# Start-up load order, LayerNorm statistics staging, PSUM copy split and unrolled batch turns in a cross-attention + FFN kernel

A Trainium2 kernel in raw Bass, reviewed for correctness before it was run.

## The reference

~~~python
import numpy as np
import jax
import jax.numpy as jnp
def _softmax(x, axis=-1):
    return jax.nn.softmax(x, axis=axis)
def _gelu(x):
    return jax.nn.gelu(x, approximate=True)
def _silu(x):
    return jax.nn.silu(x)
def _sigmoid(x):
    return jax.nn.sigmoid(x)
def _layernorm(x, axis=-1, eps=1e-05):
    m = jnp.mean(x, axis=axis, keepdims=True)
    v = jnp.var(x, axis=axis, keepdims=True)
    return (x - m) / jnp.sqrt(v + eps)
def _scatter_add(tgt, idx, src, axis=0):
    return tgt.at[idx].add(src)
def _segment_sum(src, seg, n):
    return jax.ops.segment_sum(src, seg, n)
kernel_name = 'mk_xattn_ffn_d1_seqx_r4_b34ea5'
def setup_inputs(seed: int=0):
    np.random.seed(seed)
    _w = jnp.asarray
    def _rec_inputs():
        import jax
        import jax.numpy as jnp
        _rk = jax.random.key(seed)
        x = -0.0002928 + 1 * jax.random.normal(jax.random.fold_in(_rk, 1), (8, 256, 256), jnp.float32)
        _lenS = 256 - jax.random.randint(jax.random.fold_in(_rk, 7), (8,), 0, max(1, 256 // 4) + 1, jnp.int32)
        _lenS2 = 77 - jax.random.randint(jax.random.fold_in(_rk, 8), (8,), 0, max(1, 77 // 4) + 1, jnp.int32)
        _ctx_1024P = jax.random.normal(jax.random.fold_in(_rk, 11), (8, 16, 256), jnp.float32)
        _ctx_1024c = jax.random.dirichlet(jax.random.fold_in(_rk, 511), 0.3 * jnp.ones((16,), jnp.float32), (8, 77))
        _ctx_1024t = jnp.einsum('bsk,bkd->bsd', _ctx_1024c, _ctx_1024P)
        _ctx_1024t = _ctx_1024t * jax.lax.rsqrt(jnp.mean(jnp.square(_ctx_1024t)) + 1e-12) * 0.953939
        ctx_1024 = 4.13588e-05 + 0.999923 * (_ctx_1024t + 0.3 * jax.random.normal(jax.random.fold_in(_rk, 611), (8, 77, 256), jnp.float32))
        return (x, ctx_1024)
    x, ctx_1024 = _rec_inputs()
    def _L0_xattn_setup():
        import jax, jax.numpy as jnp
        import numpy as np
        DIM = 256
        NUM_HEADS = 16
        DIM_HEAD = 64
        INNER = NUM_HEADS * DIM_HEAD
        SCALE = DIM_HEAD ** (-0.5)
        def _layernorm(x, gamma, beta, eps=1e-05):
            mu = jnp.mean(x, axis=-1, keepdims=True)
            var = jnp.mean(jnp.square(x - mu), axis=-1, keepdims=True)
            return (x - mu) * jax.lax.rsqrt(var + eps) * gamma + beta
        key = jax.random.key(seed)
        ks = jax.random.split(key, 8)
        B, SQ, SK = (2, 512, 1024)
        x = jax.random.normal(ks[0], (B, SQ, DIM), dtype=jnp.float32)
        context = jax.random.normal(ks[1], (B, SK, DIM), dtype=jnp.float32)
        ln_gamma = jnp.ones((DIM,), jnp.float32)
        ln_beta = jnp.zeros((DIM,), jnp.float32)
        w_q = jax.random.normal(ks[2], (DIM, INNER), dtype=jnp.float32) / np.sqrt(DIM)
        w_kv = jax.random.normal(ks[3], (DIM, 2 * INNER), dtype=jnp.float32) / np.sqrt(DIM)
        w_out = jax.random.normal(ks[4], (INNER, DIM), dtype=jnp.float32) / np.sqrt(INNER)
        b_out = jnp.zeros((DIM,), jnp.float32)
        gate = jnp.array([0.5], jnp.float32)
        return {'x': x, 'context': context, 'ln_gamma': ln_gamma, 'ln_beta': ln_beta, 'w_q': w_q, 'w_kv': w_kv, 'w_out': w_out, 'b_out': b_out, 'gate': gate}
    _L0_xattn_all = _L0_xattn_setup()
    _L0_xattn_in = {k: v for k, v in _L0_xattn_all.items() if k in ('ln_gamma', 'ln_beta', 'w_q', 'w_kv', 'w_out', 'b_out', 'gate')}
    del _L0_xattn_all
    def _L0_ffn_setup():
        import jax, jax.numpy as jnp
        import numpy as np
        DIM = 256
        HIDDEN = 768
        SCALE = 1.0 / 127.0
        def _dequant(w_int, dtype):
            return w_int.astype(dtype) * jnp.asarray(SCALE, dtype)
        key = jax.random.key(seed)
        k_x, k_g, k_u, k_d = jax.random.split(key, 4)
        x = jax.random.normal(k_x, (4, 512, DIM), dtype=jnp.float32)
        w_gate = jax.random.randint(k_g, (HIDDEN, DIM), -127, 128, dtype=jnp.int32)
        w_up = jax.random.randint(k_u, (HIDDEN, DIM), -127, 128, dtype=jnp.int32)
        w_down = jax.random.randint(k_d, (DIM, HIDDEN), -127, 128, dtype=jnp.int32)
        return {'x': x, 'w_gate': w_gate, 'w_up': w_up, 'w_down': w_down}
    _L0_ffn_all = _L0_ffn_setup()
    _L0_ffn_in = {k: v for k, v in _L0_ffn_all.items() if k in ('w_gate', 'w_up', 'w_down')}
    del _L0_ffn_all
    return {'x': x, 'ctx_1024': ctx_1024, 'L0_xattn_ln_gamma': _L0_xattn_in['ln_gamma'], 'L0_xattn_ln_beta': _L0_xattn_in['ln_beta'], 'L0_xattn_w_q': _L0_xattn_in['w_q'], 'L0_xattn_w_kv': _L0_xattn_in['w_kv'], 'L0_xattn_w_out': _L0_xattn_in['w_out'], 'L0_xattn_b_out': _L0_xattn_in['b_out'], 'L0_xattn_gate': _L0_xattn_in['gate'], 'L0_ffn_w_gate': _L0_ffn_in['w_gate'], 'L0_ffn_w_up': _L0_ffn_in['w_up'], 'L0_ffn_w_down': _L0_ffn_in['w_down']}
def reference(x, ctx_1024, L0_xattn_ln_gamma, L0_xattn_ln_beta, L0_xattn_w_q, L0_xattn_w_kv, L0_xattn_w_out, L0_xattn_b_out, L0_xattn_gate, L0_ffn_w_gate, L0_ffn_w_up, L0_ffn_w_down):
    import jax
    import jax.numpy as jnp
    def _L0_xattn_ref(x, context, ln_gamma, ln_beta, w_q, w_kv, w_out, b_out, gate):
        import jax, jax.numpy as jnp
        import numpy as np
        DIM = 256
        NUM_HEADS = 16
        DIM_HEAD = 64
        INNER = NUM_HEADS * DIM_HEAD
        SCALE = DIM_HEAD ** (-0.5)
        def _layernorm(x, gamma, beta, eps=1e-05):
            mu = jnp.mean(x, axis=-1, keepdims=True)
            var = jnp.mean(jnp.square(x - mu), axis=-1, keepdims=True)
            return (x - mu) * jax.lax.rsqrt(var + eps) * gamma + beta
        B, SQ, _ = x.shape
        SK = context.shape[1]
        xn = _layernorm(x, ln_gamma, ln_beta)
        q = (xn @ w_q).reshape(B, SQ, NUM_HEADS, DIM_HEAD)
        kv = context @ w_kv
        k, v = jnp.split(kv, 2, axis=-1)
        k = k.reshape(B, SK, NUM_HEADS, DIM_HEAD)
        v = v.reshape(B, SK, NUM_HEADS, DIM_HEAD)
        scores = jnp.einsum('bqhd,bkhd->bhqk', q * SCALE, k)
        attn = jax.nn.softmax(scores, axis=-1)
        out = jnp.einsum('bhqk,bkhd->bqhd', attn, v).reshape(B, SQ, INNER)
        out = out @ w_out + b_out
        return out * jnp.tanh(gate[0])
    def _L0_ffn_ref(x, w_gate, w_up, w_down):
        import jax, jax.numpy as jnp
        import numpy as np
        DIM = 256
        HIDDEN = 768
        SCALE = 1.0 / 127.0
        def _dequant(w_int, dtype):
            return w_int.astype(dtype) * jnp.asarray(SCALE, dtype)
        wg = _dequant(w_gate, x.dtype)
        wu = _dequant(w_up, x.dtype)
        wd = _dequant(w_down, x.dtype)
        gate = jnp.einsum('bsd,hd->bsh', x, wg)
        up = jnp.einsum('bsd,hd->bsh', x, wu)
        h = jax.nn.silu(gate) * up
        return jnp.einsum('bsh,dh->bsd', h, wd)
    x = x + _L0_xattn_ref(_layernorm(x, axis=-1), ctx_1024, L0_xattn_ln_gamma, L0_xattn_ln_beta, L0_xattn_w_q, L0_xattn_w_kv, L0_xattn_w_out, L0_xattn_b_out, L0_xattn_gate)
    x = x + _L0_ffn_ref(_layernorm(x, axis=-1), L0_ffn_w_gate, L0_ffn_w_up, L0_ffn_w_down)
    return x
_drawn_inputs = setup_inputs
def setup_inputs(seed=0):
    import zlib
    import numpy as np
    out = dict(_drawn_inputs(seed))
    spreads = {'L0_xattn_ln_gamma': (1.0, 0.2),
     'L0_xattn_ln_beta': (0.0, 0.539),
     'L0_xattn_b_out': (0.0, 0.1)}
    factors = {}
    for name, (base, spread) in spreads.items():
        noise = np.random.default_rng([zlib.crc32(name.encode()), seed]).standard_normal(out[name].shape)
        drawn = base * np.exp(spread * noise) if base else spread * noise
        out[name] = jnp.asarray(drawn.astype(out[name].dtype))
    for name, factor in factors.items():
        out[name] = (out[name] * factor).astype(out[name].dtype)
    return out
~~~

## The kernel before

This version passed the check below.

Parts that the change does not touch are left out, as marked.

~~~python
from contextlib import ExitStack
import concourse.bass as bass
from concourse import mybir
F32 = mybir.dt.float32
F32R = mybir.dt.float32r
I32 = mybir.dt.int32
ACT = mybir.ActivationFunctionType
ALU = mybir.AluOpType
AXIS_X = mybir.AxisListType.X
P = 128
BANK = 512
HEADS = 16
EPS = 1e-5
RSQRT_SEED = 0x5F3759DF
HOISTED = 2
PE_ORDER = "S2 T0 S3 T1 X1T V0 XT G0 T2 G1 S0 G2 G3 T3 G4 V1 G5 S1 O0 O1 D0 D1".split()
DVE_ORDER = "M2 LN1 LN Z2 X1 O0 M3 H0 Z3 H1 H2 M0 H3 H4 O1 H5 Z0 M1 R0 Z1 R1 AG Y0 Y1".split()
ACT_ORDER = "Ta C0 C1 E2 X1 O0 X C2 t0 E3 t1 h0 Tb t2 h1 C3 t3 h2 t4 h3 O1 E0 h4 t5 h5 E1".split()
POOL_ORDER = "Ta P2 X B h0 P3 h1 h2 h3 h4 Tb h5 P0 P1 LN".split()
SP_ORDER = "LN RES V OUT".split()
PE_START = "v0 v2 v1 XT v3 v4 v5 FL S0 v6 S1 v7 v8 v9".split()
ACT_START = "Ta X v3 v2 v1 v5 v4 Tb v6 E0 E1 WO".split()
DVE_START = "F0 LN v0 F2 B0 F1 B2 B1 BC BR M0 M1 Z0 v7 v8 v9 Z1".split()
POOL_START = "XS Ta X Tb P0 P1 WO".split()
ACT_TS = "1 3 4 6 7".split()
WARM_UP = (8, 12, 18, 6)
STATS_PER_JOB = 2
EXACT = 4096.0
QUANT = 1.0 / 127.0
def xattn_ffn_kernel(nc, x, ctx_in, ln_gamma, ln_beta, w_q, w_kv, w_out, b_out, gate,
                     w_gate, w_up, w_down, out):
    B, S, D = x.shape
    K = ctx_in.shape[1]
    INNER = w_q.shape[1]
    DH = INNER // HEADS
    HID = w_gate.shape[0]
    DC = D // P
    NT = S // P
    IC = INNER // P
    FC = HID // P
    HK = HEADS * K
    HG = HEADS // 2
    HB = HG // 2
    CR = B * K
    RC = (CR + P - 1) // P
    HALF = B // 2
    HC = HALF * K
    SCALE = DH ** -0.5
    NU = 2 * NT
    GK = HG * K
    BK = HB * K
    Q = NT * P
    WP = 4
    VS = 4
    LN_STEPS = 3 + 12
    X_STEPS = 4 + 12
    assert HB * K <= BANK and DC == 2 and NT == 2 and 2 * DH == P and RC == VS + 1 and K <= P
    x_dram = x.rearrange("b (t p) d -> p b t d", p=P)
    out_dram = out.rearrange("b (t p) d -> p b t d", p=P)
    ctx_rows = ctx_in.rearrange("b k d -> (b k) d")
    v_scratch = nc.dram_tensor("v_scratch", (CR, INNER), F32, kind="Internal").ap()
    whole, weights_in, parts_in, before_loop = ExitStack(), ExitStack(), ExitStack(), ExitStack()
    with whole:
        def sem(name):
            return whole.enter_context(nc.semaphore(name))
        def sb(name, shape, dt=F32, where=whole):
            return where.enter_context(nc.sbuf_tensor(name, shape, dt))
        wo_hi = sb("wo_hi", [P, IC, D], F32R)
        wo_lo = sb("wo_lo", [P, IC, D], F32R)
        wv_hi = wo_hi[:].rearrange("p i d -> p (i d)").rearrange("p (c n) -> p c n", c=DC)
        wv_lo = wo_lo[:].rearrange("p i d -> p (i d)").rearrange("p (c n) -> p c n", c=DC)
        ident = sb("ident", [P, P])
        gamma = sb("gamma", [P, DC])
        beta = sb("beta", [P, DC])
        tgate = sb("tgate", [P, 1])
        bias = sb("bias", [P, D])
        consts = sb("consts", [P, 3, B * NT])
        mean1 = sb("mean1", [P, B * NT])
# ... lines 79 to 82 left out
        inexact = sb("inexact", [1, 1], I32)
        x_ln = sb("x_ln", [P, NT, D])
        x_hat = sb("x_hat", [P, NT, D])
        with weights_in:
# ... lines 87 to 96 left out
        with parts_in:
            ctx_raw = sb("ctx_raw", [P, RC, D], where=parts_in)
            wk_raw = sb("wk_raw", [P, DC, INNER], where=parts_in)
            wk_hi = sb("wk_hi", [P, DC, INNER], F32R, where=parts_in)
            wk_lo = sb("wk_lo", [P, DC, INNER], F32R, where=parts_in)
            wq_raw = sb("wq_raw", [P, DC, INNER], where=parts_in)
        t_all = sb("t_all", [P, DC, B, HK])
        with before_loop:
            wqt_lo = sb("wqt_lo", [P, IC, D], F32R, where=before_loop)
            kt_hi = sb("kt_hi", [P, IC, CR], F32R, where=before_loop)
            kt_lo = sb("kt_lo", [P, IC, CR], F32R, where=before_loop)
            sb("gap", [P, 160 + 2 * IC * D], where=before_loop)
            wg_raw = sb("wg_raw", [P, FC, D], where=before_loop)
            wu_raw = sb("wu_raw", [P, FC, D], where=before_loop)
            wd_raw = sb("wd_raw", [P, DC, HID], where=before_loop)
            ct_hi = sb("ct_hi", [P, DC, CR], F32R, where=before_loop)
            ct_lo = sb("ct_lo", [P, DC, CR], F32R, where=before_loop)
        t_hi = sb("t_hi", [P, DC, HK], F32R)
        t_lo = sb("t_lo", [P, DC, HK], F32R)
# ... lines 116 to 120 left out
        total = sb("total", [P, NU, HG])
        v = sb("v", [K, INNER])
        with ExitStack() as after_t:
            v_out = sb("v_out", [P, VS, INNER], where=after_t)
            wo_raw = sb("wo_raw", [P, IC, D], where=after_t)
        pt = sb("pt", [K, HG, Q])
        o_hi = sb("o_hi", [P, IC, Q], F32R)
        o_lo = sb("o_lo", [P, IC, Q], F32R)
        with ExitStack() as raw_read:
            wu_t = sb("wu_t", [P, DC, HID], where=raw_read)
            wd_t = sb("wd_t", [P, FC, D], where=raw_read)
# ... lines 132 to 135 left out
        x2_lo = sb("x2_lo", [P, DC, Q], F32R)
        with ExitStack() as v_made:
            sb("slot", [P, NT, D], where=v_made)
            wg_t = sb("wg_t", [P, DC, HID], where=v_made)
        stream = sb("stream", [P, 2, NT, D])
        tanh_g = sb("tanh_g", [P, 2, Q])
        hid = sb("hid", [P, 2, Q])
        stats = sb("stats", [P, NT, 6])
        mv = sb("mv", [P, NT, 2])
        var_eps = sb("var_eps", [P, NT])
        half_var = sb("half_var", [P, NT])
        rstd = sb("rstd", [P, NT])
        tmp = sb("tmp", [P, NT])
        spare = sb("spare", [P, 1])
        spare_pool = sb("spare_pool", [P, NT])
        ps = whole.enter_context(nc.psum_tensor("ps", [P, 8, BANK], F32))
        ps_s = ps[:, 0:4, :].rearrange("p (u r) n -> p u r n", u=2)
        ps_p = ps[:, 4:6, :]
        ps_m = ps[:, 6:8, :]
        s_in = {n: sem(f"in_{n}") for n in "ctx wq wv wo wg wu wd small".split()}
        s_wk = [sem(f"in_wk_{i}") for i in range(WP)]
        s_xs = [sem(f"x_for_stats_{i}") for i in range(2)]
        s_vfirst, s_vrest = sem("v_first_rows_stored"), sem("v_other_rows_stored")
        s_ident0, s_ident = sem("ident_zeroed"), sem("ident_ready")
        s_job = sem("job_done")
        s_act, s_dve = sem("job_copied_by_act"), sem("job_copied_by_dve")
        s_wkh, s_wkl = sem("wk_hi_ready"), sem("wk_lo_ready")
        s_wvh, s_wvl = sem("wv_hi_ready"), sem("wv_lo_ready")
        s_woh, s_wol = sem("wo_hi_ready"), sem("wo_lo_ready")
        s_float = [sem(f"{n}_made_float") for n in ("wg", "wu", "wd")]
        s_large = [sem(f"largest_of_{n}") for n in ("wg", "wu", "wd")]
        s_row, s_rows = sem("largest_of_a_partition"), sem("largest_of_partitions_transposed")
        s_flag = sem("inexact_flag_step")
        s_wf = [sem(f"{n}_in_place") for n in ("wg", "wu", "wd")]
        s_tgate, s_bias = sem("tanh_gate_ready"), sem("bias_ready")
        s_stat, s_aggr, s_ln = sem("x_stats_done"), sem("x_aggr_done"), sem("x_norm_step")
        xln_in, xres_in, v_in, y_out = sem("xln_in"), sem("xres_in"), sem("v_in"), sem("y_out")
        scores_done, pt_done, pv_done = sem("scores_done"), sem("pt_done"), sem("pv_done")
        xt_done, x2t_done, gu_done = sem("xt_done"), sem("x2t_done"), sem("gu_done")
# ... lines 175 to 188 left out
        def last_user(b, name):
            at = shared.index(name) - 2
            while at >= 0:
                n, k = shared[at], int(shared[at][1]) if shared[at][1].isdigit() else 0
                if n == "XT" and not (isinstance(b, int) and b >= B - 1):
                    return xn_done, DC * (b + 2)
# ... lines 195 to 198 left out
                if not (isinstance(b, int) and b == 0):
# ... lines 200 to 203 left out
                    if n[0] == "D":
                        return y_done, NT * (b - 1) + k + 1
                at -= 2
            return None
        def wait(eng, s, value):
            if isinstance(value, int) and value <= 0:
                return
            eng.wait_ge(s, value)
        jobs = [("ctx", r) for r in range(RC)]
        for step in "k0 k1 k2 w0 w1 k3 k4 w2 w3 k5 k6 k7".split():
            jobs += [("k" if step[0] == "k" else "wq", int(step[1:]))]
        jobs += [("t", i, n, c) for i in range(IC) for n in range(2) for c in range(DC)]
        first_t, last_t = jobs.index(("t", 0, 0, 0)), len(jobs) - 1
        first_v = len(jobs)
        jobs += [("v", r, n) for r in range(RC) for n in range(2)]
        last_v = len(jobs) - 1
        first_f = len(jobs)
        stand_in = {n: first_f + i for i, n in enumerate(m for m in PE_ORDER if m == "X1T" or m[0] in "GD")}
        copied_at = {"X1" if n == "X1T" else ("H" if n[0] == "G" else "Y") + n[1]: m for n, m in stand_in.items()}
        jobs += [(w, f) for w in ("wg", "wu", "wd") for f in range(FC // 2)]
        other = 6 + 1 - bank["XT"]
        def banks_of(n):
            j = jobs[n]
            if j[0] == "ctx":
                return [j[1]]
            if j[0] == "k":
                at = 2 * ((j[1] + 1) % 3)
                return [at, at + 1]
            if j[0] == "wq":
                return [6 + j[1] % 2]
            if j[0] == "t":
                at = 2 * ((n - first_t) % 4)
                return [at, at + 1]
            if j[0] == "v":
                return [(4, 5, other)[(n - first_v) % 3]]
            return [6 + bank[{m: n for n, m in stand_in.items()}[n]]]
        def job_of(token):
            if token[0] == "v":
                return first_v + int(token[1:])
        act_t = {first_t + i for i in range(4 * IC) if str(i % 8) in ACT_TS}
        both = [n for n in range(first_t)]
        act_jobs = both + sorted(act_t) + [job_of(s) for s in ACT_START if job_of(s) is not None]
        dve_jobs = both + [n for n in range(first_t, first_v) if n not in act_t]
        dve_jobs += [job_of(s) for s in DVE_START if job_of(s) is not None]
        dve_jobs += [copied_at[s] for s in DVE_ORDER if s in copied_at]
        by_act = {n: i + 1 for i, n in enumerate(act_jobs)}
        by_dve = {n: i + 1 for i, n in enumerate(dve_jobs)}
        holder, before = {}, []
        for n in range(len(jobs)):
            before.append(sorted({holder[k] for k in banks_of(n) if k in holder}))
            holder.update({k: n for k in banks_of(n)})
        def evacuated(eng, n):
            if n in by_act:
                eng.wait_ge(s_act, by_act[n])
            if n in by_dve:
                eng.wait_ge(s_dve, by_dve[n])
        turn_parity = [0]
        def residual_of(b, ago=0):
            return stream[:, (turn_parity[0] + ago) % 2]
        def last(b):
            return isinstance(b, int) and b == B
        def gate_up_psum(b, f):
            return ps[:, f, :] if last(b) else ps_m[:, bank[f"G{f}"], :]
        def rows(r):
            return min(P, CR - r * P)
        def psum_of(n):
            j, b = jobs[n], banks_of(n)[0]
            if j[0] == "ctx":
                return ps[:, b, 0:DC * P].rearrange("p (c r) -> p c r", c=DC)[:, :, 0:rows(j[1])]
            if j[0] == "v":
                return ps[0:rows(j[1]), b, :]
            if j[0] == "k":
                return ps[:, b:b + 2, 0:HC]
            if j[0] == "t":
                return ps[:, b:b + 2, 0:HC].rearrange("p e (b k) -> p e b k", k=K)
            return ps[:, b, :].rearrange("p (c r) -> p c r", c=2)
        def target(n):
            j = jobs[n]
            if j[0] == "v":
                return v_out[0:rows(j[1]), j[1] % VS, j[2] * BANK:(j[2] + 1) * BANK]
            if j[0] == "wg":
                return wg_t[:, :, j[1] * 2 * P:(j[1] + 1) * 2 * P]
# ... lines 286 to 291 left out
        def parts(n):
            j = jobs[n]
            if j[0] == "ctx":
                cols = slice(j[1] * P, j[1] * P + rows(j[1]))
                return [(psum_of(n), ct_hi[:, :, cols], ct_lo[:, :, cols])]
            if j[0] == "k":
# ... lines 298 to 312 left out
        def start(order, stages):
            for name in order:
# ... lines 315 to 317 left out
                elif part == "next":
                    fn(0, *args)
                else:
                    stages["job"](job_of(name))
        def batches(eng, order, stages):
            def body(b, now=True, ffn=True, nxt=True, parity=1):
                turn_parity[0] = b % 2 if isinstance(b, int) else parity
                for name in order:
                    part, fn, *args = stages[name]
                    if part == "now" and now:
                        fn(b, *args)
                    if part == "ffn" and ffn:
                        fn(b, *args)
                    if part == "ffn" and not ffn and "fill" in stages:
                        stages["fill"](name)
                    if part == "next" and nxt:
                        fn(b + 1, *args)
            body(0, ffn=False)
            with eng.Fori(0, (B - 2) // 2) as pair:
                body(2 * pair + 1)
                body(2 * pair + 2, parity=0)
            body(B - 1, nxt=False)
            body(B, now=False, nxt=False)
        block = whole.enter_context(nc.Block())
        @block.sync
        def _(sp):
            def weights_in_place(i):
                for f in range(FC // 2):
                    evacuated(sp, first_f + i * FC // 2 + f)
                sp.dma_start((wg, wu, wd)[i][:].bitcast(F32), (wg_t, wu_t, wd_t)[i][:]).then_inc(s_wf[i], 16)
            def load_res(b):
                if isinstance(b, int) and b == 0:
                    sp.wait_ge(s_job, last_v + 1)
                if isinstance(b, int) and b == 1:
                    sp.wait_ge(s_wf[0], 16)
                if not (isinstance(b, int) and b < 2):
                    sp.wait_ge(y_out, 16 * (b - 1))
                sp.dma_start(residual_of(b), x_dram[:, b]).then_inc(xres_in, 16)
            def load_ln(n):
                wait(sp, xhat_done, NT * n)
                sp.dma_start(x_ln[:], x_dram[:, n]).then_inc(xln_in, 16)
            def store(b):
                sp.wait_ge(y_done, NT * b)
                sp.dma_start(out_dram[:, b - 1], residual_of(b, 1)).then_inc(y_out, 16)
            def load_v(n):
                if isinstance(n, int) and n == 1:
                    weights_in_place(0)
                    weights_in_place(1)
                    sp.wait_ge(s_vrest, 16 * (RC - 1))
                wait(sp, pv_done, NU * n)
                sp.dma_start(v[:], v_scratch.rearrange("(b k) n -> b k n", k=K)[n]).then_inc(v_in, 16)
                if isinstance(n, int) and n == 1:
                    weights_in_place(2)
            sp.dma_start(ctx_raw[:, 0:RC - 1, :],
                         ctx_rows[0:(RC - 1) * P, :].rearrange("(r p) d -> p r d", p=P)).then_inc(s_in["ctx"], 16)
            sp.dma_start(ctx_raw[0:rows(RC - 1), RC - 1, :], ctx_rows[(RC - 1) * P:CR, :]).then_inc(s_in["ctx"], 16)
            w_kv_rows = w_kv.rearrange("(c p) n -> p c n", p=P)
            for i in range(WP):
                cols = slice(i * INNER // WP, (i + 1) * INNER // WP)
                sp.dma_start(wk_raw[:, :, cols], w_kv_rows[:, :, cols]).then_inc(s_wk[i], 16)
                if i == 0:
                    sp.dma_start(wq_raw[:], w_q.rearrange("(c p) n -> p c n", p=P)).then_inc(s_in["wq"], 16)
            sp.dma_start(wv_raw[:], w_kv_rows[:, :, INNER:2 * INNER]).then_inc(s_in["wv"], 16)
            for name, raw, w in (("wg", wg_raw, w_gate), ("wu", wu_raw, w_up), ("wd", wd_raw, w_down)):
                sp.dma_start(raw[:].bitcast(I32), w.rearrange("(r p) n -> p r n", p=P)).then_inc(s_in[name], 16)
            for b in range(B - 1, -1, -1):
                if b < B - 2:
                    sp.wait_ge(s_stat, NT * (B - 2 - b))
                sp.dma_start((x_hat if b % 2 else x_ln)[:], x_dram[:, b]).then_inc(xln_in if b == 0 else s_xs[b % 2], 16)
            sp.wait_ge(s_job, last_t + 1)
            sp.dma_start(wo_raw[:], w_out.rearrange("(i p) n -> p i n", p=P)).then_inc(s_in["wo"], 16)
            for r in range(RC):
                for n in range(2):
                    evacuated(sp, first_v + 2 * r + n)
                sp.dma_start(v_scratch[r * P:r * P + rows(r), :],
                             v_out[0:rows(r), r % VS, :]).then_inc(s_vfirst if r == 0 else s_vrest, 16)
                if r == 1:
                    sp.wait_ge(s_vfirst, 16)
                    load_v(0)
            batches(sp, SP_ORDER, {"RES": ("now", load_res), "LN": ("next", load_ln),
                                   "OUT": ("ffn", store), "V": ("next", load_v)})
            sp.wait_ge(y_out, 16 * B)
        @block.tensor
        def _(pe):
            mm = nc.tensor.matmul
            def job(n):
                j = jobs[n]
                kind = j[0]
                for m in before[n]:
# ... lines 407 to 410 left out
                o = psum_of(n)
                if kind == "ctx":
                    m = rows(j[1])
                    for c in range(DC):
                        ins = nc.tensor.transpose(o[:, c, :], ctx_raw[0:m, j[1], c * P:(c + 1) * P], ident[0:m, 0:m])
                if kind == "k":
                    i = j[1]
                    if i == 0:
                        evacuated(pe, RC - 1)
                    if i % (IC // WP) == 0:
                        pe.wait_ge(s_wkl, i // (IC // WP) + 1)
                    ws = slice(i * P, (i + 1) * P)
                    for n2 in range(2):
                        cols = slice(n2 * HC, (n2 + 1) * HC)
                        for c in range(DC):
                            mm(o[:, n2, :], wk_hi[:, c, ws], ct_hi[:, c, cols], start=c == 0, stop=False)
                            mm(o[:, n2, :], wk_hi[:, c, ws], ct_lo[:, c, cols], start=False, stop=False)
                            ins = mm(o[:, n2, :], wk_lo[:, c, ws], ct_hi[:, c, cols], start=False, stop=c == DC - 1)
                if kind == "wq":
                    if j[1] == 0:
                        pe.wait_ge(s_in["wq"], 16)
                    for a in range(2):
                        i = 2 * j[1] + a
                        for c in range(DC):
                            ins = nc.tensor.transpose(o[:, a, c * P:(c + 1) * P],
                                                      wq_raw[:, c, i * P:(i + 1) * P], ident[:])
                if kind == "t":
                    i, half, c = j[1:]
                    if half == 0 and c == 0:
                        evacuated(pe, jobs.index(("k", i)))
                        evacuated(pe, jobs.index(("wq", i // 2)))
                    cols = slice(half * HC, (half + 1) * HC)
                    ws = slice(c * P, (c + 1) * P)
# ... lines 444 to 458 left out
                if kind in ("wg", "wu", "wd"):
# ... lines 460 to 464 left out
                    for a in range(2):
                        for c in range(2):
# ... lines 467 to 470 left out
                            else:
                                raw = wg_raw if kind == "wg" else wu_raw
                                ins = nc.tensor.transpose(o[:, c, a * P:(a + 1) * P],
                                                          raw[:, 2 * j[1] + a, c * P:(c + 1) * P], ident[:])
                ins.then_inc(s_job, 1)
            def warm_up(at, times):
                for _ in range(times):
                    mm(ps[:, at, 0:P], ident[:], ident[:], start=True, stop=True)
# ... lines 479 to 483 left out
            warm_up(7, WARM_UP[0])
            pe.wait_ge(s_in["ctx"], 32)
            for n in range(first_v):
                job(n)
# ... lines 488 to 607 left out
            def project(b, t):
# ... lines 609 to 615 left out
                ts = slice(t * P, (t + 1) * P)
                for i in range(IC):
                    mm(o, o_hi[:, i, ts], wo_hi[:, i, :], start=i == 0, stop=False)
                    mm(o, o_hi[:, i, ts], wo_lo[:, i, :], start=False, stop=False)
                    ins = mm(o, o_lo[:, i, ts], wo_hi[:, i, :], start=False, stop=i == IC - 1)
                ins.then_inc(proj_done, 1)
            def stages_of(general):
                stages = {"X1T": ("ffn", transpose_x1), "XT": ("next", transpose_x)}
                for u in range(NU):
                    stages[f"S{u}"] = ("next" if u < HOISTED else "now", scores, u)
                    stages[f"T{u}"] = ("now", transpose_probs, u // NT, u % NT)
                for t in range(NT):
                    stages[f"V{t}"] = ("now", values, t)
                    stages[f"D{t}"] = ("ffn", down, t, general)
                    stages[f"O{t}"] = ("now", project, t)
                for f in range(FC):
                    stages[f"G{f}"] = ("ffn", gate_up, f, general)
                stages["job"], stages["fill"] = job, lambda name: job(stand_in[name])
                stages["FL"] = ("start", transpose_largest)
                return stages
            start(PE_START, stages_of(False))
            pe.wait_ge(s_flag, 2)
            inexact_here = pe.value_load(inexact[0:1, 0:1])
            with pe.If(inexact_here > 0):
                batches(pe, PE_ORDER, stages_of(True))
            with pe.Else():
                batches(pe, PE_ORDER, stages_of(False))
        @block.scalar
        def _(act):
            act.dma_start(gamma[:], ln_gamma.rearrange("(c p) -> p c", p=P),
                          allow_slow_non_contiguous=True).then_inc(s_in["small"], 16)
            act.dma_start(beta[:], ln_beta.rearrange("(c p) -> p c", p=P),
                          allow_slow_non_contiguous=True).then_inc(s_in["small"], 16)
            act.dma_start(tgate[:], gate.rearrange("(a n) -> a n", a=1).to_broadcast([P, 1])).then_inc(s_in["small"], 16)
            act.dma_start(bias[:], b_out.rearrange("(a n) -> a n", a=1).to_broadcast([P, D])).then_inc(s_in["small"], 16)
            def copy(n):
                act.wait_ge(s_job, n + 1)
                if n < first_t:
                    for part in parts(n):
                        ins = nc.scalar.copy(part[1], part[0])
                    ins.then_inc(s_act, 1)
                else:
                    if jobs[n][0] == "v" and jobs[n][1] == VS:
                        act.wait_ge(s_vfirst, 16)
                    nc.scalar.copy(target(n), psum_of(n)).then_inc(s_act, 1)
            def wk_part(i):
                cols = slice(i * INNER // WP, (i + 1) * INNER // WP)
                act.wait_ge(s_wk[i], 16)
                nc.scalar.copy(wk_hi[:, :, cols], wk_raw[:, :, cols]).then_inc(s_wkh, 1)
            def wout_hi():
                act.wait_ge(s_in["wo"], 16)
                act.wait_ge(s_job, last_v + 1)
                nc.scalar.copy(wo_hi[:], wo_raw[:]).then_inc(s_woh, 1)
            for n in act_jobs:
                if n < first_v:
                    copy(n)
                if jobs[n] == ("ctx", RC - 1):
                    for i in range(WP // 2):
                        wk_part(i)
                if jobs[n][0] == "k" and jobs[n][1] < WP // 2:
                    wk_part(jobs[n][1] + WP // 2)
                if n == first_t - 1:
                    act.wait_ge(s_in["small"], 64)
                    nc.scalar.activation(tgate[:], tgate[:], ACT.Tanh).then_inc(s_tgate, 1)
            def exponentials(b, u):
                act.wait_ge(sub_done, NU * b + u + 1)
                nc.scalar.activation(probs[:, u, :], probs[:, u, :], ACT.Exp, scale=SCALE).then_inc(exp_done, 1)
            def copy_pt(b, g, t):
                for q in range(2):
                    m = 4 * g + 2 * t + q
                    act.wait_ge(pt_done, 8 * b + m + 1)
                    if t == 0 and q == 0:
                        wait(act, pv_done, NU * b + 2 * g)
                        if isinstance(b, int) and b == 0 and g == 0:
                            act.wait_ge(s_vrest, 16 * (RC - 1))
                    nc.scalar.copy(pt[:, q * HB:(q + 1) * HB, t * P:(t + 1) * P],
                                   ps_p[0:K, m % 2, :].rearrange("k (h q) -> k h q", h=HB)).then_inc(pt_copied, 1)
# ... lines 693 to 700 left out
            def split_t(n, g):
                if isinstance(n, int) and n == 0:
                    act.wait_ge(s_job, last_t + 1)
                    act.wait_ge(s_dve, max(by_dve[m] for m in by_dve if m <= last_t))
                    act.wait_ge(s_act, max(by_act[m] for m in by_act if m <= last_t))
                if not (isinstance(n, int) and n == 0):
                    act.wait_ge(scores_done, NU * (n - 1) + NT * (g + 1))
# ... lines 708 to 710 left out
            def affine_x(n):
# ... lines 712 to 715 left out
                for c in range(DC):
                    nc.scalar.activation(xn[:, c, :], ps_m[:, bank["XT"], c * Q:(c + 1) * Q], ACT.Identity,
                                         scale=gamma[:, c:c + 1], bias=beta[:, c:c + 1]).then_inc(xn_done, 1)
                act.wait_ge(xn_done, DC * (n + 1))
                if not (isinstance(n, int) and n == 0):
# ... lines 721 to 748 left out
        def _(pool):
# ... lines 750 to 755 left out
            for i in range(WP):
                cols = slice(i * INNER // WP, (i + 1) * INNER // WP)
                pool.wait_ge(s_wkh, i + 1)
                nc.gpsimd.tensor_tensor(wk_lo[:, :, cols], wk_raw[:, :, cols], wk_hi[:, :, cols].bitcast(F32),
                                        ALU.subtract).then_inc(s_wkl, 1)
            pool.wait_ge(s_in["wv"], 16)
            nc.gpsimd.tensor_copy(wv_hi, wv_raw[:]).then_inc(s_wvh, 1)
            pool.wait_ge(s_wvh, 1)
            nc.gpsimd.tensor_tensor(wv_lo, wv_raw[:], wv_hi.bitcast(F32), ALU.subtract).then_inc(s_wvl, 1)
            steps = [0]
            def step(ins):
# ... lines 767 to 780 left out
            def wout_lo():
                pool.wait_ge(s_woh, 1)
                nc.gpsimd.tensor_tensor(wo_lo[:], wo_raw[:], wo_hi[:].bitcast(F32), ALU.subtract).then_inc(s_wol, 1)
            def normalise(b, u):
                pool.wait_ge(rec_done, NU * b + u + 1)
# ... lines 786 to 815 left out
            def bias_x(b):
                if isinstance(b, int) and b == 0:
                    pool.wait_ge(s_bias, 1)
                pool.wait_ge(xres_in, 16 * (b + 1))
                nc.gpsimd.tensor_tensor(residual_of(b), residual_of(b), bias[:].unsqueeze(1).to_broadcast([P, NT, D]),
                                        ALU.add).then_inc(xres_biased, 1)
            stages = {"Ta": ("next", split_t, 0), "Tb": ("next", split_t, 1), "B": ("now", bias_x),
                      "X": ("next", split_xn), "LN": ("now", norm_scale)}
            for u in range(NU):
                stages[f"P{u}"] = ("next" if u < HOISTED else "now", normalise, u)
            for f in range(FC):
                stages[f"h{f}"] = ("ffn", split_h, f)
            stages["XS"], stages["WO"] = ("start", x_scales), ("start", wout_lo)
            start(POOL_START, stages)
            batches(pool, POOL_ORDER, stages)
        @block.vector
        def _(dve):
            def copy(n):
                dve.wait_ge(s_job, n + 1)
                if n < first_t:
                    dve.wait_ge(s_act, by_act[n])
                    for psum, hi, lo in parts(n):
                        ins = nc.vector.tensor_tensor(lo, psum, hi.bitcast(F32), ALU.subtract)
                    ins.then_inc(s_dve, 1)
                else:
                    if jobs[n][0] == "v" and jobs[n][1] == VS:
                        dve.wait_ge(s_vfirst, 16)
                    nc.vector.tensor_copy(target(n), psum_of(n)).then_inc(s_dve, 1)
            def stat(i):
                b, t = B - 1 - i // NT, i % NT
                if b == 0:
                    dve.wait_ge(xln_in, 16)
                else:
                    dve.wait_ge(s_xs[b % 2], 16 * ((B - b - 1) // 2 + 1))
                if i >= 2:
                    dve.wait_ge(s_aggr, i - 1)
                nc.vector.bn_stats(stats1[:, i % 2, :], (x_hat if b % 2 else x_ln)[:, t, :]).then_inc(s_stat, 1)
                dve.wait_ge(s_stat, i + 1)
                nc.vector.bn_aggr(mv1[:, NT * b + t, :], stats1[:, i % 2, :]).then_inc(s_aggr, 1)
            def to_float(i):
                name, raw = (("wg", wg_raw), ("wu", wu_raw), ("wd", wd_raw))[i]
                dve.wait_ge(s_in[name], 16)
                nc.vector.tensor_copy(raw[:], raw[:].bitcast(I32)).then_inc(s_float[i], 1)
            def largest_weight(i):
                dve.wait_ge(s_float[i], 1)
                raw = (wg_raw, wu_raw, wd_raw)[i]
                nc.vector.tensor_reduce(largest[:, i:i + 1], raw[:].rearrange("p a b -> p (a b)"), AXIS_X, ALU.max,
                                        apply_absolute_value=True).then_inc(s_large[i], 1)
            def largest_of_partition():
                for s in s_large:
                    dve.wait_ge(s, 1)
                nc.vector.reduce_max(largest_row[:], largest[:], AXIS_X).then_inc(s_row, 1)
            def exactness():
                dve.wait_ge(s_rows, 1)
                nc.vector.reduce_max(largest_of_all[:], ps[0:1, 3, 0:P], AXIS_X).then_inc(s_flag, 1)
                dve.wait_ge(s_flag, 1)
                nc.vector.tensor_scalar(inexact[:], largest_of_all[:], EXACT, None, ALU.is_gt).then_inc(s_flag, 1)
            stats_at = 0
            for n in dve_jobs:
                if n < first_v:
                    copy(n)
                if first_t <= n < first_v:
                    for _ in range(STATS_PER_JOB):
                        if stats_at < B * NT:
                            stat(stats_at)
                            stats_at += 1
                if n == first_t - 1:
                    dve.wait_ge(s_tgate, 1)
                    nc.vector.tensor_scalar(bias[:], bias[:], tgate[:, 0:1], None, ALU.mult).then_inc(s_bias, 1)
            def maxima(b, u):
                dve.wait_ge(scores_done, NU * b + u + 1)
                s = ps_s[:, u % 2, :, 0:BK].rearrange("p r (h k) -> p r h k", k=K)
                if not (isinstance(b, int) and b == 0):
                    dve.wait_ge(sub_done, NU * (b - 1) + u + 1)
                nc.vector.reduce_max(top[:, u, :].rearrange("p (r h) -> p r h", r=2), s, AXIS_X).then_inc(max_done, 1)
                dve.wait_ge(max_done, NU * b + u + 1)
                if not (isinstance(b, int) and b == 0):
                    dve.wait_ge(pt_done, 8 * (b - 1) + 2 * (u + 1))
                nc.vector.tensor_tensor(
                    probs[:, u, :].rearrange("p (r h k) -> p r h k", r=2, k=K), s,
                    top[:, u, :].rearrange("p (r h) -> p r h", r=2).unsqueeze(3).to_broadcast([P, 2, HB, K]),
                    ALU.subtract).then_inc(sub_done, 1)
            def sums(b, u):
# ... lines 899 to 930 left out
            def normalise_x(n):
                if isinstance(n, int) and n == 0:
                    dve.wait_ge(s_ln, X_STEPS)
                dve.wait_ge(xln_in, 16 * (n + 1))
                if not (isinstance(n, int) and n == 0):
                    dve.wait_ge(xt_done, n)
# ... lines 937 to 945 left out
            def residual(b, t):
# ... lines 947 to 952 left out
                dve.wait_ge(x1_done, NT * b + t + 1)
                nc.vector.bn_stats(stats[:, t, :], x1).then_inc(stat_done, 1)
            def aggregate(b):
                dve.wait_ge(stat_done, NT * (b + 1))
# ... lines 957 to 1002 left out
_INS = ["x", "ctx_1024", "L0_xattn_ln_gamma", "L0_xattn_ln_beta", "L0_xattn_w_q", "L0_xattn_w_kv",
        "L0_xattn_w_out", "L0_xattn_b_out", "L0_xattn_gate", "L0_ffn_w_gate", "L0_ffn_w_up", "L0_ffn_w_down"]
def kernel(**inputs):
# ... lines 1006 to 1010 left out
    for name in _INS:
        a = np.ascontiguousarray(inputs[name])
        arrays[f"in_{name}"] = a
        args.append(nc.dram_tensor(f"in_{name}", a.shape, mybir.dt.from_np(a.dtype), kind="ExternalInput").ap())
    shape = arrays["in_x"].shape
    args.append(nc.dram_tensor("out", shape, F32, kind="ExternalOutput").ap())
# ... lines 1017 to 1020 left out
~~~

## The change

The change shortens the start-up phase. Key weights and context are loaded first. Six batches of `x` are loaded ahead with no wait, using the still empty `wo_raw` buffer plus `x_hat` and `x_ln` as rooms. The VectorE statistics move into the gaps between the `k`, `wq` and first `t` copies, and the `t` copies are re-divided between ScalarE and VectorE on a period of 16. The small parameters move to the sync queue, `wk_part(0)` runs before the context copies, and the batch loop over pairs becomes straight code.

~~~diff
--- before.py
+++ after.py
@@ -21,11 +21,11 @@
 PE_START = "v0 v2 v1 XT v3 v4 v5 FL S0 v6 S1 v7 v8 v9".split()
 ACT_START = "Ta X v3 v2 v1 v5 v4 Tb v6 E0 E1 WO".split()
 DVE_START = "F0 LN v0 F2 B0 F1 B2 B1 BC BR M0 M1 Z0 v7 v8 v9 Z1".split()
 POOL_START = "XS Ta X Tb P0 P1 WO".split()
-ACT_TS = "1 3 4 6 7".split()
+ACT_TS = "1 3 5 6 8 10 12 13 15".split()
+STATS_AFTER = "k2 w1 k3 k4 k5 k6 t0 t1".split()
 WARM_UP = (8, 12, 18, 6)
-STATS_PER_JOB = 2
 EXACT = 4096.0
 QUANT = 1.0 / 127.0
 def xattn_ffn_kernel(nc, x, ctx_in, ln_gamma, ln_beta, w_q, w_kv, w_out, b_out, gate,
                      w_gate, w_up, w_down, out):
@@ -153,9 +153,9 @@
         ps_p = ps[:, 4:6, :]
         ps_m = ps[:, 6:8, :]
         s_in = {n: sem(f"in_{n}") for n in "ctx wq wv wo wg wu wd small".split()}
         s_wk = [sem(f"in_wk_{i}") for i in range(WP)]
-        s_xs = [sem(f"x_for_stats_{i}") for i in range(2)]
+        s_xs = [sem(f"x_for_stats_{i}") for i in range(5)]
         s_vfirst, s_vrest = sem("v_first_rows_stored"), sem("v_other_rows_stored")
         s_ident0, s_ident = sem("ident_zeroed"), sem("ident_ready")
         s_job = sem("job_done")
         s_act, s_dve = sem("job_copied_by_act"), sem("job_copied_by_dve")
@@ -239,9 +239,9 @@
             return [6 + bank[{m: n for n, m in stand_in.items()}[n]]]
         def job_of(token):
             if token[0] == "v":
                 return first_v + int(token[1:])
-        act_t = {first_t + i for i in range(4 * IC) if str(i % 8) in ACT_TS}
+        act_t = {first_t + i for i in range(4 * IC) if str(i % 16) in ACT_TS}
         both = [n for n in range(first_t)]
         act_jobs = both + sorted(act_t) + [job_of(s) for s in ACT_START if job_of(s) is not None]
         dve_jobs = both + [n for n in range(first_t, first_v) if n not in act_t]
         dve_jobs += [job_of(s) for s in DVE_START if job_of(s) is not None]
@@ -259,8 +259,10 @@
                 eng.wait_ge(s_dve, by_dve[n])
         turn_parity = [0]
         def residual_of(b, ago=0):
             return stream[:, (turn_parity[0] + ago) % 2]
+        x_room = [wo_raw[:, NT * i:NT * (i + 1), :] for i in range(4)] + [x_hat[:], x_ln[:]]
+        room_of = [0, 1, 2, 3, 4, 0, 1, 5]
         def last(b):
             return isinstance(b, int) and b == B
         def gate_up_psum(b, f):
             return ps[:, f, :] if last(b) else ps_m[:, bank[f"G{f}"], :]
@@ -332,11 +334,10 @@
                         stages["fill"](name)
                     if part == "next" and nxt:
                         fn(b + 1, *args)
             body(0, ffn=False)
-            with eng.Fori(0, (B - 2) // 2) as pair:
-                body(2 * pair + 1)
-                body(2 * pair + 2, parity=0)
+            for b in range(1, B - 1):
+                body(b)
             body(B - 1, nxt=False)
             body(B, now=False, nxt=False)
         block = whole.enter_context(nc.Block())
         @block.sync
@@ -367,25 +368,33 @@
                 wait(sp, pv_done, NU * n)
                 sp.dma_start(v[:], v_scratch.rearrange("(b k) n -> b k n", k=K)[n]).then_inc(v_in, 16)
                 if isinstance(n, int) and n == 1:
                     weights_in_place(2)
-            sp.dma_start(ctx_raw[:, 0:RC - 1, :],
-                         ctx_rows[0:(RC - 1) * P, :].rearrange("(r p) d -> p r d", p=P)).then_inc(s_in["ctx"], 16)
-            sp.dma_start(ctx_raw[0:rows(RC - 1), RC - 1, :], ctx_rows[(RC - 1) * P:CR, :]).then_inc(s_in["ctx"], 16)
             w_kv_rows = w_kv.rearrange("(c p) n -> p c n", p=P)
             for i in range(WP):
                 cols = slice(i * INNER // WP, (i + 1) * INNER // WP)
                 sp.dma_start(wk_raw[:, :, cols], w_kv_rows[:, :, cols]).then_inc(s_wk[i], 16)
                 if i == 0:
-                    sp.dma_start(wq_raw[:], w_q.rearrange("(c p) n -> p c n", p=P)).then_inc(s_in["wq"], 16)
-            sp.dma_start(wv_raw[:], w_kv_rows[:, :, INNER:2 * INNER]).then_inc(s_in["wv"], 16)
+                    sp.dma_start(ctx_raw[:, 0:RC - 1, :],
+                                 ctx_rows[0:(RC - 1) * P, :].rearrange("(r p) d -> p r d", p=P)).then_inc(s_in["ctx"], 16)
+                    sp.dma_start(ctx_raw[0:rows(RC - 1), RC - 1, :], ctx_rows[(RC - 1) * P:CR, :]).then_inc(s_in["ctx"], 16)
+            sp.dma_start(wq_raw[:], w_q.rearrange("(c p) n -> p c n", p=P)).then_inc(s_in["wq"], 16)
+            for i in (0, 1, 2, 3, 4, 7, 5, 6):
+                if i == 5:
+                    sp.dma_start(wv_raw[:], w_kv_rows[:, :, INNER:2 * INNER]).then_inc(s_in["wv"], 16)
+                if i in (5, 6):
+                    sp.wait_ge(s_stat, NT * (room_of[i] + 1))
+                sp.dma_start(x_room[room_of[i]], x_dram[:, B - 1 - i]).then_inc(
+                    xln_in if i == B - 1 else s_xs[room_of[i]], 16)
+            sp.dma_start(gamma[:], ln_gamma.rearrange("(c p) -> p c", p=P),
+                          allow_slow_non_contiguous=True).then_inc(s_in["small"], 16)
+            sp.dma_start(beta[:], ln_beta.rearrange("(c p) -> p c", p=P),
+                          allow_slow_non_contiguous=True).then_inc(s_in["small"], 16)
+            sp.dma_start(tgate[:], gate.rearrange("(a n) -> a n", a=1).to_broadcast([P, 1])).then_inc(s_in["small"], 16)
+            sp.dma_start(bias[:], b_out.rearrange("(a n) -> a n", a=1).to_broadcast([P, D])).then_inc(s_in["small"], 16)
             for name, raw, w in (("wg", wg_raw, w_gate), ("wu", wu_raw, w_up), ("wd", wd_raw, w_down)):
                 sp.dma_start(raw[:].bitcast(I32), w.rearrange("(r p) n -> p r n", p=P)).then_inc(s_in[name], 16)
-            for b in range(B - 1, -1, -1):
-                if b < B - 2:
-                    sp.wait_ge(s_stat, NT * (B - 2 - b))
-                sp.dma_start((x_hat if b % 2 else x_ln)[:], x_dram[:, b]).then_inc(xln_in if b == 0 else s_xs[b % 2], 16)
-            sp.wait_ge(s_job, last_t + 1)
+            sp.wait_ge(s_stat, NT * B)
             sp.dma_start(wo_raw[:], w_out.rearrange("(i p) n -> p i n", p=P)).then_inc(s_in["wo"], 16)
             for r in range(RC):
                 for n in range(2):
                     evacuated(sp, first_v + 2 * r + n)
@@ -641,14 +650,8 @@
             with pe.Else():
                 batches(pe, PE_ORDER, stages_of(False))
         @block.scalar
         def _(act):
-            act.dma_start(gamma[:], ln_gamma.rearrange("(c p) -> p c", p=P),
-                          allow_slow_non_contiguous=True).then_inc(s_in["small"], 16)
-            act.dma_start(beta[:], ln_beta.rearrange("(c p) -> p c", p=P),
-                          allow_slow_non_contiguous=True).then_inc(s_in["small"], 16)
-            act.dma_start(tgate[:], gate.rearrange("(a n) -> a n", a=1).to_broadcast([P, 1])).then_inc(s_in["small"], 16)
-            act.dma_start(bias[:], b_out.rearrange("(a n) -> a n", a=1).to_broadcast([P, D])).then_inc(s_in["small"], 16)
             def copy(n):
                 act.wait_ge(s_job, n + 1)
                 if n < first_t:
                     for part in parts(n):
@@ -665,13 +668,14 @@
             def wout_hi():
                 act.wait_ge(s_in["wo"], 16)
                 act.wait_ge(s_job, last_v + 1)
                 nc.scalar.copy(wo_hi[:], wo_raw[:]).then_inc(s_woh, 1)
+            wk_part(0)
             for n in act_jobs:
                 if n < first_v:
                     copy(n)
                 if jobs[n] == ("ctx", RC - 1):
-                    for i in range(WP // 2):
+                    for i in range(1, WP // 2):
                         wk_part(i)
                 if jobs[n][0] == "k" and jobs[n][1] < WP // 2:
                     wk_part(jobs[n][1] + WP // 2)
                 if n == first_t - 1:
@@ -841,16 +845,17 @@
                     if jobs[n][0] == "v" and jobs[n][1] == VS:
                         dve.wait_ge(s_vfirst, 16)
                     nc.vector.tensor_copy(target(n), psum_of(n)).then_inc(s_dve, 1)
             def stat(i):
-                b, t = B - 1 - i // NT, i % NT
+                n, t = i // NT, i % NT
+                b, at = B - 1 - n, room_of[n]
                 if b == 0:
                     dve.wait_ge(xln_in, 16)
                 else:
-                    dve.wait_ge(s_xs[b % 2], 16 * ((B - b - 1) // 2 + 1))
+                    dve.wait_ge(s_xs[at], 16 if n < 5 else 32)
                 if i >= 2:
                     dve.wait_ge(s_aggr, i - 1)
-                nc.vector.bn_stats(stats1[:, i % 2, :], (x_hat if b % 2 else x_ln)[:, t, :]).then_inc(s_stat, 1)
+                nc.vector.bn_stats(stats1[:, i % 2, :], x_room[at][:, t, :]).then_inc(s_stat, 1)
                 dve.wait_ge(s_stat, i + 1)
                 nc.vector.bn_aggr(mv1[:, NT * b + t, :], stats1[:, i % 2, :]).then_inc(s_aggr, 1)
             def to_float(i):
                 name, raw = (("wg", wg_raw), ("wu", wu_raw), ("wd", wd_raw))[i]
@@ -869,17 +874,19 @@
                 dve.wait_ge(s_rows, 1)
                 nc.vector.reduce_max(largest_of_all[:], ps[0:1, 3, 0:P], AXIS_X).then_inc(s_flag, 1)
                 dve.wait_ge(s_flag, 1)
                 nc.vector.tensor_scalar(inexact[:], largest_of_all[:], EXACT, None, ALU.is_gt).then_inc(s_flag, 1)
-            stats_at = 0
+            def stats_after(name):
+                if name in STATS_AFTER:
+                    for t in range(NT):
+                        stat(NT * STATS_AFTER.index(name) + t)
             for n in dve_jobs:
                 if n < first_v:
                     copy(n)
-                if first_t <= n < first_v:
-                    for _ in range(STATS_PER_JOB):
-                        if stats_at < B * NT:
-                            stat(stats_at)
-                            stats_at += 1
+                if n < first_t:
+                    stats_after(jobs[n][0][0] + str(jobs[n][1]))
+                elif n < first_v:
+                    stats_after(f"t{dve_jobs.index(n) - first_t}")
                 if n == first_t - 1:
                     dve.wait_ge(s_tgate, 1)
                     nc.vector.tensor_scalar(bias[:], bias[:], tgate[:, 0:1], None, ALU.mult).then_inc(s_bias, 1)
             def maxima(b, u):
~~~

## The check

The check is the build for the chip, then a run in the instruction-level simulator with its race detector on. The run must end, and the outputs must be finite and agree with the reference within bounds. The ways it can end:

A. it passes
B. a data race: two accesses to the same memory (SBUF, PSUM or DRAM) that nothing orders, a PSUM bank conflict among them
C. a semaphore race: a wait that different increments can meet, or an increment or clear that is not ordered with a wait and can change what the wait sees
D. deadlock or hang: instructions wait on each other for ever, whether the build finds the cycle, the simulator stops, or the run times out
E. NaN or inf turns up in an output or on the way
F. wrong values: finite, but they differ from the reference by more than the check allows
G. a read of memory that was never written or still holds another tile's data, or an access out of bounds
H. the build refuses the kernel: no space, an operand or instruction that the hardware rules do not allow, or a check of the builder such as low-precision accumulation
I. the chip stops the program with an error

## The review, before the run

**`wo_raw` as landing room (highest risk).** It used to be written only after `s_job >= last_t + 1`; now `x` lands there at once.
- Offsets are in fp32 words from the end of `t_all`. `wqt_lo` 2048, `kt_hi` 4928 and `kt_lo` 4928 end at 11904. `gap` (160+4096) runs to 16160, where `wg_raw` starts.
- In the later layout `t_hi`/`t_lo` take 4928. The five hidden tensors are most likely `xn`, its two halves, `probs` and `top`: 1536+2464+32. Then `total` 32 and `v` 1024 reach 10016.
- `v_out` ends at 14112 and `wo_raw` at exactly 16160. So `wo_raw` lies wholly inside `gap`, which nothing touches. The exact match supports the guess.
- `v_out` still overlaps `kt_lo`, but its writers wait for `v` jobs, which PE runs after every `t` job.

**Room reuse.**
- `room_of = [0,1,2,3,4,0,1,5]`. Load 5 waits for `s_stat >= 2` and load 6 for `s_stat >= 4`, so both readers of the old room are done.
- keep The second DMA on `s_xs[0]` or `s_xs[1]` is issued only after the first 16 was observed. Its partial increments, which the Trainium skill's DMA page describes, therefore cannot satisfy the earlier wait.
- `w_out` waits for `s_stat >= NT * B` = 16. Every `bn_stats` is done by then, and each had waited for its own load.

**Statistics count.** `STATS_AFTER` has eight names. The job order k2, w1, k3, k4, k5, k6, then DVE `t0`, `t1` visits them in index order, so `i` runs 0 to 15. `i = 0` and `i = 2` are not in `ACT_TS`, so both DVE names exist. `mv1` indexing is unchanged.

**Deadlock.**
- Before its first `s_stat` wait SP has issued wk, ctx, wq, x 0–4 and 7, and wv. The path to k2 needs only wk, ctx and the identity.
- `s_stat >= 4` is met after w1. Loads 5 and 6 are needed after k6 and `t0`.
- The small loads follow load 6. ACT waits for 64 only after k7, and DVE's `s_tgate` wait follows that. There is no cycle.

**`wk_part`.** The order is still 0,1,2,3: one before the loop, one after the last ctx, two after k0 and k1. Pool's `s_wkh` waits match.

**Copy split.**
- `by_act` and `by_dve` are rebuilt from the lists, so `evacuated` follows. ACT takes 18 of 32 `t` jobs, DVE 14.
- Job 29 (banks 2, 3) moves to ACT and job 30 (banks 4, 5) to DVE; job 31 stays on ACT.
- The transposed maxima land in bank 3. In `PE_START`, v0 waits for job 30 on `s_dve` and v2 for job 31 on `s_act`. Both engines copy in order, so all 32 jobs are evacuated before `FL`, `XT` and `S0`.
- `t` copies overwrite `parts_in`, but all k and wq matmuls precede them on PE.

**Unrolling.**
- Turns 1–6 are now integers, and `b % 2` gives the same parity as before.
- `load_res(1)` now takes its `s_wf[0]` wait; `stream[:, 1]` overlays `wg_t`. That DMA was issued in `load_v(1)` on turn 0, so the wait is satisfiable.
- Its `y_out` wait is skipped for `b < 2`, which asked for 0 anyway. Later `y_out` waits ask for every store issued so far.
- `maxima` and `split_t` have positive wait values at 1. Where a value can be zero, as in `load_v` and `copy_pt`, the `wait` helper drops it.

**Other checks.** The small loads share one semaphore with a wait for all four. Three more semaphores stay below the limit. SBUF allocation is unchanged. Arithmetic is the same; only engine and order differ.

**Least trusted place.** The FFN stages in the omitted lines are now called with integer `b == 1` for the first time. A guard that treats every integer turn as late, or a direct `wait_ge` with a negative value, would break. The visible guards test specific values, so this is a small residue. Hidden warm-up matmuls that target a `t` bank are a second.

Chances: A 0.76, B 0.09, C 0.02, D 0.04, E 0.01, F 0.02, G 0.02, H 0.03, I 0.01.

Forecast: A.

## The result

The version passed the check. It also gave the right result on a Trainium2 chip.

## Which parts matter

Each of these was run through the same check:

- the change without its part at lines 336 to 387 (from `with eng.Fori(0, (B - 2) // 2) as pair:`) of the kernel before: read memory that it had not written, or went out of bounds ("RuntimeError: Attempt to read data for sbuf tensor wo_raw (id: 57) accessed memory that's uninitialized")
- the change without its part at lines 645 to 669 (from `act.dma_start(gamma[:], ln_gamma.rearrange("(c p) -> p c", p=P),`) of the kernel before: read memory that it had not written, or went out of bounds ("RuntimeError: Attempt to read data for sbuf tensor wk_hi (id: 34) accessed memory that's uninitialized")

## Why

**`wo_raw` as a landing room.**
- The visible sizes put `gap` at words 11904 to 16160 after `t_all` (2048 + 4928 + 4928, then 160 + 4096).
- If lines 116 to 120 hold 4032 words, `wo_raw` takes 14112 to 16160, inside that range. Nothing can name the `gap` tensor. That sum is inferred, because the lines are left out.
- The pass with the race detector on agrees with it.

**Loads and `stat` must name the same rooms.**
- `stat` reads `x_room[at]`, and only the new sync-queue code fills `wo_raw` with `x`.
- The run without lines 336 to 387 shows what happens otherwise. The old loop filled only `x_hat` and `x_ln`. It still posted 16 to `s_xs[0]`, from the load of batch 6 into `x_ln`.
- So `stat(0)` would get past its wait and read `wo_raw[:, 0, :]`, which no one had written. That matches the error on `wo_raw`. The semaphore index matched, but the buffer behind it did not.

**Room reuse.**
- Rooms 0 and 1 are used twice. `sp.wait_ge(s_stat, NT * (room_of[i] + 1))` asks for 2 and then 4, so both readers of each room have finished.
- The second load on `s_xs[0]` or `s_xs[1]` is issued only after DVE saw the first 16. The wait for 32 therefore means the second load.
- `sp.wait_ge(s_stat, NT * B)` holds `w_out` back until all 16 `bn_stats` are done.
- Dropping either wait would let a load overwrite rows still to be read (not run).

**No cycle.** The eight names in `STATS_AFTER` come up in list order in `dve_jobs`. The count of 4 is reached after `w1`, and loads 5 and 6 are first read after `k6` and `t0`. ACT waits for the small loads at `n == first_t - 1`, which is `k7`, later than `w1`. Moving an early statistic behind `t0` could make the small loads wait on jobs that wait on `tgate` (not run).

**`wk_part(0)` and the shortened `range`.**
- `s_wkh` counts parts; it does not say which. Pool takes count 1 to mean part 0.
- `wk_part(0)` before the loop and `range(1, WP // 2)` inside it keep the order 0, 1, 2, 3.
- The run without lines 645 to 669 lost the first call and kept the shortened range. Part 1 then posts the first count, and Pool reads the columns of part 0 unwritten. That matches the error on `wk_hi`.

**Copy split.** `by_act` and `by_dve` are built from the same lists that the engines walk, so `evacuated` follows the new split. ACT takes 18 of the 32 `t` jobs and DVE 14. Fixed positions from the old list would have waited on the wrong copy (not run).

**Unrolled turns.** Turns 1 to 6 are now Python integers. `b % 2` gives the old parity, and the special case for `b == 1` in `load_res` now takes effect. It waits for `s_wf[0]`, and the DMA that posts it is issued earlier on the same queue, in `load_v(1)`.

**What is not settled.** The first partial run reverted the loop and the loads together, and its error names a start-up buffer, so it says nothing about unrolling alone. The second dropped `wk_part(0)` and put the small loads back on the ACT queue beside those on the sync queue, and its error speaks only for the former. The new `ACT_TS` was never reverted by itself.

## On a chip

A simulator pass leaves open how loads in flight land on a real chip; the Trainium skill's page "DMA: Bandwidth & Descriptors" says the engines of one DMA finish independently and only the full count of 16 means the data has landed. The waits here ask for full counts, which rests on the code: a second load on `s_xs[0]` or `s_xs[1]` is issued only after the first was seen, and the two context loads and the four small loads, which share a semaphore while in flight, are waited for at their totals of 32 and 64. The chip run shown gave the right result.

## The review in hindsight

The forecast was right. The deciding steps were the address sum that put `wo_raw` "wholly inside `gap`" and the room count: "The second DMA on `s_xs[0]` or `s_xs[1]` is issued only after the first 16 was observed." Both were worked out with numbers from the code, except for the sizes of the five left-out tensors, which the review marked as a guess.

The two partial runs bear on lines that the review had checked: the pairing of loads with `room_of`, and "The order is still 0,1,2,3".

The review closed the latter with "Pool's `s_wkh` waits match", which is correct but brief. It did not say that the count carries no part number, so that a missing first part would be hidden until the read.

The places it trusted least, the left-out FFN stages at integer `b == 1` and hidden matmuls on a `t` bank, produced no failure.

## What to carry to other kernels

When loads are moved to new buffers, check that the writer's buffer and the reader's buffer come from the same table; a semaphore count can be met by a load that went elsewhere, as the `wo_raw` run shows. When one of several counted pieces is moved out of a loop, check that every piece is still produced once and in the order the consumer assumes, because a counting semaphore does not say which piece arrived. Before a room is filled again, find the wait that covers its last reader and confirm that the earlier load's full count had been seen.
